# Eight-batch Mamba scan, adapter mixture, grouped attention and gated state pipeline

A Trainium2 kernel in raw Bass, and a series of changes to it. Each change is traced through the code, then its result is given.

Each engine runs one program in which `merged` interleaves two streams unit by unit: stream A runs the Mamba block for batch `b + 1`, and stream B runs the later layers for batch `b`. Within stream A, sixteen units `(c, h)` alternate between two `hb` buffers: Pool writes the scan input, ScalarE writes `dA`, VectorE scans and multiplies by `Cb`, Pool sums the four slices in place, and TensorE accumulates the result over `h` in `PA[0]` or `PA[2]`. Stream B uses PSUM banks 3 to 7 and reuses regions such as `heads`, `outs` and `turns` under several names. Counting semaphores order the engines inside an iteration. Between iterations `ended` drains each compute engine, and `next_phase` clears the counters and raises `phase`.

## The inputs

The reference program's inputs, by name, type and shape:

~~~text
x: float32 [8, 256, 256]
ctx_768: float32 [8, 256, 192]
L0_attn_ln_g: float32 [256]
L0_attn_ln_b: float32 [256]
L0_attn_W_in: float32 [256, 1024]
L0_attn_conv_w: float32 [512, 4]
L0_attn_conv_b: float32 [512]
L0_attn_W_xp: float32 [512, 33]
L0_attn_W_dt: float32 [1, 512]
L0_attn_b_dt: float32 [512]
L0_attn_A_log: float32 [512, 16]
L0_attn_D: float32 [512]
L0_attn_W_out: float32 [512, 256]
L0_xattn_Wv: float32 [128, 256]
L0_xattn_bv: float32 [128]
L0_xattn_Wt: float32 [128, 192]
L0_xattn_bt: float32 [128]
L0_ffn_Wg: float32 [4, 256]
L0_ffn_bg: float32 [4]
L0_ffn_Wi: float32 [1024, 256]
L0_ffn_Wo: float32 [256, 1024]
L0_ffn_A: float32 [4, 4, 256]
L0_ffn_B: float32 [4, 1024, 4]
L1_attn_Wq: float32 [1024, 256]
L1_attn_Wk: float32 [256, 256]
L1_attn_Wv: float32 [256, 256]
L1_attn_Wo: float32 [256, 1024]
L1_attn_qA: float32 [8, 256]
L1_attn_qB: float32 [1024, 8]
L1_attn_kA: float32 [8, 256]
L1_attn_kB: float32 [256, 8]
L1_attn_vA: float32 [8, 256]
L1_attn_vB: float32 [256, 8]
L1_attn_oA: float32 [8, 1024]
L1_attn_oB: float32 [256, 8]
L1_xattn_ln1_g: float32 [256]
L1_xattn_ln1_b: float32 [256]
L1_xattn_ln2_g: float32 [192]
L1_xattn_ln2_b: float32 [192]
L1_xattn_Wq: float32 [256, 256]
L1_xattn_bq: float32 [256]
L1_xattn_Wk: float32 [192, 256]
L1_xattn_bk: float32 [256]
L1_xattn_Wv: float32 [192, 256]
L1_xattn_bv: float32 [256]
L1_xattn_Wo: float32 [256, 256]
L1_xattn_bo: float32 [256]
L1_ffn_wf: float32 [256, 256]
L1_ffn_uf: float32 [256, 256]
L1_ffn_bf: float32 [256]
L1_ffn_wi: float32 [256, 256]
L1_ffn_ui: float32 [256, 256]
L1_ffn_bi: float32 [256]
L1_ffn_wc: float32 [256, 256]
L1_ffn_uc: float32 [256, 256]
L1_ffn_bc: float32 [256]
L1_ffn_wo: float32 [256, 256]
L1_ffn_uo: float32 [256, 256]
L1_ffn_bo: float32 [256]
L1_ffn_in_c: float32 [256]
~~~

## The kernel

This version passes the check below. Parts that the changes do not touch are left out, as marked.

~~~python
from contextlib import ExitStack
import numpy as np
import concourse.bass as bass
from concourse import mybir
F32 = mybir.dt.float32
ALU = mybir.AluOpType
ACT = mybir.ActivationFunctionType
AX = mybir.AxisListType.X
P = 128
NB, S, D = 8, 256, 256
T = S // P
KD = D // P
CTX = 192
CTX2 = CTX - P
DI, NS, TAPS = 512, 16, 4
EC = DI // P
HN = 4
VH = 128
NE, RK = 4, 4
NLOW = NE * RK
FF = 1024
FC = FF // P
NQ, NKV, HD = 16, 4, 64
GH = NQ // NKV
HH = HD // 2
LORA = 8
LSCALE = 2.0
E2 = 256
EPS = 1e-5
BIG = 1e8
UH = NS // HN
UNITS = [(c, h) for c in range(EC) for h in range(UH)]
NA = 25
NB_UNITS = 49
AFTER = {0: [0], 1: [1], 2: [2], 3: [3], 5: [4], 8: [5], 9: [6], 10: [7], 11: [8], 12: [9], 13: [10], 14: [11], 17: [12], 20: [13], 23: [14],
         26: [15], 29: [16], 32: [17], 35: [18], 37: [19], 38: [20], 40: [21], 42: [22], 43: [23], 44: [24]}
ORDER = [x for b in range(NB_UNITS) for x in [("B", b)] + [("A", a) for a in AFTER.get(b, [])]]
assert [u for n, u in ORDER if n == "A"] == list(range(NA))
COUNTED = """
loads_mamba loads_rest prep_pool prep_halves prep_act prep_pe prep_evac
dve_own act_own pool_own
a_x a_var a_rstd a_norm a_xnT_ps a_xnT a_in_ps a_tap a_conv a_z_tanh a_silu_z a_xc_tanh a_xc
a_xpj_ps a_xpj a_store a_B a_C a_dtl_ps a_u a_ln a_dt a_dtx a_dA a_dBx a_scan a_hC a_pairs a_four a_y_ps a_gated a_out_ps
a1_norm
b_var b_rstd b_ctx b_cxT_ps b_cxT b_tT_ps b_tT b_xT_ps b_xT b_vT_ps b_vT b_ss_ps b_ss b_rn b_diag b_row_ps b_dots_ps
b1_norm
f_xT_ps f_xT f_gl_ps f_exp f_exp_in f_low f_lowT_ps f_lowT f_wdiag f_w_ps f_wrow f_z1_ps f_z2_ps f_r f_h f_out_ps
f1_norm
t_xT_ps t_xT t_k_ps t_rot t_kro t_kT t_v_ps t_v t_q_ps t_ro t_qT0 t_qT1 t_qT2 t_qT3 t_s_ps t_max t_p t_pT_ps t_pT t_o_ps t_o t_oT_ps t_oT
t_out_ps t1_norm
c_norm c2_norm c_xT_ps c_xT c_x2T_ps c_x2T c_q_ps c_q c_k_ps c_k c_v_ps c_v c_s_ps c_max c_p
c_pT_ps c_pT c_ctx_ps c_ctx c_out_ps c_x4b c_res c1_norm
l_xT_ps l_xT l_g_ps l_u_ps l_tanh l_state l_xw_ps l_xw l_kept e_load_w0 e_load_w1 e_load_x0 e_load_x1
e_cu_ps e_sum e_tanh e_var e_rstd e_norm e_store
""".split()
NORMS = {"a": ("a", 1), "a1": ("a", 2), "b1": ("b", 1), "f1": ("b", 2), "t1": ("b", 3), "c2": ("b", 4), "c": ("b", 5), "c1": ("b", 6)}
class Own:
    def __init__(self, eng, sem):
        self.eng, self.sem, self.n = eng, sem, 0
    def did(self, ins):
        ins.then_inc(self.sem, 1)
        self.n += 1
    def wait(self):
        self.eng.wait_ge(self.sem, self.n)
    def link(self, ins):
        self.did(ins)
        self.wait()
def build(nc, A, out):
    with ExitStack() as ctx:
        def sb(name, shape):
            return ctx.enter_context(nc.sbuf_tensor(name, shape, F32))
        phase = ctx.enter_context(nc.semaphore("phase"))
        arrived = ctx.enter_context(nc.semaphore("arrived"))
        s = {n: ctx.enter_context(nc.semaphore(n)) for n in COUNTED}
        numbers = sorted(x.num for x in s.values())
        assert numbers == list(range(numbers[0], numbers[-1] + 1))
        bank = [ctx.enter_context(nc.psum_tensor(f"bank{i}", [P, 512], F32)) for i in range(8)]
        scratch = nc.dram_tensor("xpj_scratch", (2 * NS + 1, S), F32, kind="Internal").ap()
        kept_x = nc.dram_tensor("kept_x", (NB, P, T * D), F32, kind="Internal").ap()
        kept_w = nc.dram_tensor("kept_w", (NB, P, T * D), F32, kind="Internal").ap()
# ... lines 81 to 88 left out
        w_i = sb("w_i", [P, KD, FF]); w_o = sb("w_o", [P, FC, D]); prio = sb("prio", [P, NE])
        w_q = sb("w_q", [P, KD, NQ * HD]); w_k = sb("w_k", [P, KD, NKV * HD]); w_v = sb("w_v", [P, KD, NKV * HD])
        w_ao = sb("w_ao", [P, 8, D])
        cs = sb("cs", [P, 4, S])
# ... lines 93 to 96 left out
        w_ho = sb("w_ho", [P, KD, D]); u_ho = sb("u_ho", [P, KD, D]); b_ho = sb("b_ho", [P, D]); in_c = sb("in_c", [P, KD])
        ident = sb("ident", [P, P]); ones = sb("ones", [P, P]); neghalf = sb("neghalf", [P, 16])
        scans = sb("scans", [P, 4 * HN, S])
        heads = sb("heads", [P, 12, S])
        outs = sb("outs", [P, 8, S])
        turns = sb("turns", [P, 8, S])
        lora_ao = outs[0:LORA, 0:4, :].rearrange("p a b -> p (a b)")
        qb = outs[0:LORA, 4:8, :].rearrange("p a b -> p (a b)")
        lora_a = heads[0:LORA, 0:3, :]
        kb, vb, obm = heads[0:LORA, 3, :], heads[0:LORA, 4, :], heads[0:LORA, 5, :]
        x0 = sb("x0", [P, T, D])
        conv = sb("conv", [P, EC, S]); zg = sb("zg", [P, EC, S]); xc = sb("xc", [P, EC, S])
        xpj = sb("xpj", [2 * NS + 1, S]); dt = sb("dt", [P, EC, S]); dtx = conv
        Bb = sb("Bb", [P, NS, S]); Cb = sb("Cb", [P, NS, S])
        dA = [scans[:, i * HN:(i + 1) * HN, :] for i in range(2)]
        hb = [scans[:, (2 + i) * HN:(3 + i) * HN, :] for i in range(2)]
        zdt = hb[0]
        udt = tz = hb[1]
        xn = xT_free = Cb[:, 0:2, :]
        xnT = Cb[:, 2:4, :]
        res = dtx[:, 0:2, :]
        x1 = sb("x1", [P, T, D])
        x2 = sb("x2", [P, T, D]); x3 = sb("x3", [P, T, D]); x4 = x2; x5 = x3
        xT = sb("xT", [P, KD, S]); cx = sb("cx", [P, T, CTX]); cxT = sb("cxT", [P, 2, S])
        sq, rscale = outs[:, 0:2, :], outs[:, 2:4, :]
        tT, vT = outs[:, 4, :], outs[:, 5, :]
        ss = sb("ss", [P, 4]); rn = sb("rn", [P, 4]); diag = sb("diag", [P, 2, T, P])
        sm = sb("sm", [P, 12, T, NE]); sc2 = sb("sc2", [P, 8, T])
        low = sb("low", [P, 2, T, NLOW])
        lowT, wrow = heads[0:NLOW, 0:2, :], heads[:, 2:4, :]
        r1 = heads[:, 4:8, :].rearrange("p (j a) s -> p j a s", j=2)
        r2 = heads[:, 8:12, :].rearrange("p (j a) s -> p j a s", j=2)
        hT = turns
        rot = turns[:, 0:4, :].rearrange("p (j a) s -> p j a s", j=2)
        rot2 = turns[:, 4:8, :].rearrange("p (j a) s -> p j a s", j=2)
        ro = outs[:, 4:8, :].rearrange("p (j a) s -> p j a s", j=2)
        kT = heads[:, 0:4, :]
        qT = heads[:, 4:12, :].rearrange("p (g j) s -> p g j s", g=NKV)
        v1 = sb("v1", [P, T, NKV, HD + 1])
        nmax = sb("nmax", [P, 4, T]);
        pe_ = turns[:, 0:4, :].rearrange("p (j a) s -> p j a s", j=2)
        pT = turns[:, 4:8, :].rearrange("p (j a) s -> p j a s", j=2)
        rs = sb("rs", [P, 2, T, 2])
        ob = outs[:, :, :].rearrange("p (t a) (h d) -> p t (a h) d", t=T, d=HD)
        oT = heads[:, 4:12, :]
        x1n, x4b, x2n = turns[:, 2:4, :], turns[:, 6:8, :], outs[:, 6:8, 0:CTX]
        x2T = cxT
        q1, k1, v1x, cT = outs[:, 0:2, :], outs[:, 2:4, :], outs[:, 4:6, :], outs[:, 6:8, :]
        sums = sb("sums", [P, T]); rsum = sb("rsum", [P, T])
        tg = heads[:, 0:6, :].rearrange("p (g k) s -> p g k s", g=3)
        ug = heads[:, 6:10, :].rearrange("p (g k) s -> p g k s", g=2)
        xw = heads[:, 10:12, :].rearrange("p a s -> p (a s)")
        state = sb("state", [P, KD, S])
        cu = x1[:, :, :].rearrange("p a s -> p (a s)")
        XS = Bb[:, :, :].rearrange("p (b t) s -> p b (t s)", t=T)
        XW = Cb[:, :, :].rearrange("p (b t) s -> p b (t s)", t=T)
# ... lines 153 to 156 left out
        def stats(dve, own, src, tag):
            ln_st = ln_sts[tag in ("a", "a1")]
            for t in range(T):
                own.did(dve.bn_stats(ln_st[:, t, :], src[:, t, :]))
            own.wait()
            for t in range(T):
                own.did(dve.bn_aggr(ln_mv[tag][:, t, :], ln_st[:, t, :]))
            own.wait()
            dve.tensor_scalar(ln_var[tag][:, :], ln_mv[tag][:, :, 1], EPS, None, ALU.add).then_inc(s[NORMS[tag][0] + "_var"], 1)
        def rstd(pool, tag):
            pool.wait_ge(s[NORMS[tag][0] + "_var"], NORMS[tag][1])
            pool.tensor_tensor(ln_rs[tag][:, :], ln_var[tag][:, :], neghalf[:, 0:T], ALU.pow).then_inc(s[NORMS[tag][0] + "_rstd"], 1)
        def normal(dve, src, dst, tag):
            dve.wait_ge(s[NORMS[tag][0] + "_rstd"], NORMS[tag][1])
            for t in range(T):
                dve.tensor_scalar(dst[:, t, :], src[:, t, :], ln_mv[tag][:, t, 0:1], ln_rs[tag][:, t:t + 1],
                                  ALU.subtract, ALU.mult).then_inc(s[tag + "_norm"], 1)
        def turn(pe, src, bk, sem):
            for k in range(KD):
                for t in range(T):
                    last = pe.transpose(bk[:, k * S + t * P:k * S + t * P + P], src[:, t, k * P:(k + 1) * P], ident[:, :])
            last.then_inc(s[sem], 1)
        def mm(pe, o, pairs, start=True):
            n = len(pairs)
            for i, (l, r) in enumerate(pairs):
                last = pe.matmul(o, l, r, start=(start and i == 0), stop=(i == n - 1), skip_group_check=True)
            return last
        def flat(ap):
            return ap.rearrange("p a b -> p (a b)")
        PA = bank[0:3]
        def a_sp(sp, b):
            yield 0
            sp.dma_start(x0[:, :, :], A["x"][bass.ds(b, 1), :, :].rearrange("a (t p) d -> p (a t) d", p=P)).then_inc(s["a_x"], 16)
            yield 3
            sp.wait_ge(s["a_xpj"], 1)
            sp.dma_start(scratch, xpj[:, :]).then_inc(s["a_store"], 16)
            sp.wait_ge(s["a_store"], 16)
            sp.dma_start(Bb[:, :, :], scratch[0:NS, :].partition_broadcast(P)).then_inc(s["a_B"], 16)
            sp.dma_start(Cb[:, :, :], scratch[NS:2 * NS, :].partition_broadcast(P)).then_inc(s["a_C"], 16)
        def a_dve(dve, own):
            yield 0
# ... lines 198 to 224 left out
            yield 4
            dve.wait_ge(s["a_u"], 1)
            dve.wait_ge(s["a_xc"], EC)
            own.link(dve.tensor_scalar(flat(conv[:, :, :]), flat(udt[:, :, :]), 1.0, 1.0, ALU.add, ALU.subtract))
            own.link(dve.tensor_tensor(flat(conv[:, :, :]), flat(udt[:, :, :]), flat(conv[:, :, :]), ALU.subtract))
            dve.wait_ge(s["a_ln"], 1)
            own.link(dve.tensor_tensor(flat(conv[:, :, :]), flat(conv[:, :, :]), flat(dt[:, :, :]), ALU.add))
            dve.scalar_tensor_tensor(flat(dt[:, :, :]), flat(zdt[:, :, :]), 0.0, flat(conv[:, :, :]), ALU.max, ALU.add).then_inc(s["a_dt"], 1)
            dve.wait_ge(s["a_dt"], 1)
            dve.tensor_tensor(flat(dtx[:, :, :]), flat(dt[:, :, :]), flat(xc[:, :, :]), ALU.mult).then_inc(s["a_dtx"], 1)
            for u, (c, h) in enumerate(UNITS):
                yield 6 + u
                H = hb[u % 2]
                dve.wait_ge(s["a_dA"], u + 1)
                dve.wait_ge(s["a_dBx"], u + 1)
                dve.tensor_tensor_scan(flat(H[:, :, :]), flat(dA[u % 2][:, :, :]), flat(H[:, :, :]), 0.0, ALU.mult, ALU.add).then_inc(s["a_scan"], 1)
                dve.wait_ge(s["a_scan"], u + 1)
                if u == 0:
                    dve.wait_ge(s["a_C"], 16)
                dve.tensor_tensor(flat(H[:, :, :]), flat(H[:, :, :]), flat(Cb[:, h * HN:(h + 1) * HN, :]), ALU.mult).then_inc(s["a_hC"], 1)
                if h == 1 and c >= 1:
                    skip(dve, own, c - 1)
            yield 23
            skip(dve, own, EC - 1)
            yield 24
            dve.wait_ge(s["a_out_ps"], 1)
            own.link(dve.scalar_tensor_tensor(flat(res[:, :, :]), flat(x0[:, :, :]), 2.0, PA[1][:, :], ALU.mult, ALU.add))
            stats(dve, own, res, "a1")
            normal(dve, res, x1, "a1")
        def skip(dve, own, c):
            dve.wait_ge(s["a_y_ps"], UH * (c + 1))
            own.link(dve.scalar_tensor_tensor(xc[:, c, :], xc[:, c, :], d_skip[:, c:c + 1], [PA[0], PA[2]][c % 2][:, 0:S], ALU.mult, ALU.add))
            dve.tensor_tensor(zg[:, c, :], xc[:, c, :], zg[:, c, :], ALU.mult).then_inc(s["a_gated"], 1)
        def a_pool(pool, own):
            yield 0
            rstd(pool, "a")
            yield 5
            pool.wait_ge(s["a_dtx"], 1)
            pool.wait_ge(s["a_B"], 16)
            def four(u):
                H = hb[u % 2]
                pool.wait_ge(s["a_hC"], u + 1)
                pool.tensor_tensor(H[:, 0:2, :], H[:, 0:2, :], H[:, 2:4, :], ALU.add).then_inc(s["a_pairs"], 1)
                pool.wait_ge(s["a_pairs"], u + 1)
                pool.tensor_tensor(H[:, 0, :], H[:, 0, :], H[:, 1, :], ALU.add).then_inc(s["a_four"], 1)
            for u, (c, h) in enumerate(UNITS):
                yield 5 + u
                if u >= 2:
                    pool.wait_ge(s["a_y_ps"], u - 1)
                pool.tensor_tensor(hb[u % 2][:, :, :], dtx[:, c:c + 1, :].to_broadcast([P, HN, S]), Bb[:, h * HN:(h + 1) * HN, :],
                                   ALU.mult).then_inc(s["a_dBx"], 1)
                if u >= 1:
                    four(u - 1)
            yield 5 + len(UNITS)
            four(len(UNITS) - 1)
            yield 24
            rstd(pool, "a1")
        def a_act(act, own):
            yield 0
            act.wait_ge(s["a_xnT_ps"], 1)
            for k in range(KD):
                act.activation(xnT[:, k, :], PA[0][:, k * S:(k + 1) * S], ACT.Identity, bias=ln_b[:, k:k + 1],
                               scale=ln_g[:, k:k + 1]).then_inc(s["a_xnT"], 1)
            yield 1
            for j in range(2):
                act.wait_ge(s["a_in_ps"], j + 1)
                for i in range(2):
                    e = 2 * j + i
                    act.activation(conv[:, e, :], PA[1 + j][:, i * S:(i + 1) * S], ACT.Identity, bias=conv_bh[:, e:e + 1],
                                   scale=conv_wh[:, e, TAPS - 1:TAPS]).then_inc(s["a_tap"], 1)
            yield 2
            for j in range(2):
                act.wait_ge(s["a_in_ps"], j + 3)
                act.activation(flat(tz[:, 2 * j:2 * j + 2, :]), [PA[0], PA[1]][j][:, :], ACT.Tanh).then_inc(s["a_z_tanh"], 1)
            for e in range(EC):
                act.wait_ge(s["a_conv"], e + 1)
                act.activation(xc[:, e, :], conv[:, e, :], ACT.Tanh).then_inc(s["a_xc_tanh"], 1)
            yield 3
            act.wait_ge(s["a_xpj_ps"], 1)
            act.activation(xpj[:, :], PA[2][0:2 * NS + 1, 0:S], ACT.Copy).then_inc(s["a_xpj"], 1)
            yield 4
            act.wait_ge(s["a_dtl_ps"], 1)
            for c in range(EC):
                own.did(act.activation(zdt[:, c, :], PA[0][:, 0:S], ACT.Identity, bias=b_dt[:, c:c + 1], scale=w_dt[:, c:c + 1]))
            own.wait()
            own.link(act.activation(flat(udt[:, :, :]), flat(zdt[:, :, :]), ACT.Abs))
            act.activation(flat(udt[:, :, :]), flat(udt[:, :, :]), ACT.Exp, scale=-1.0).then_inc(s["a_u"], 1)
            act.wait_ge(s["a_u"], 1)
            act.activation(flat(dt[:, :, :]), flat(udt[:, :, :]), ACT.Ln, bias=1.0).then_inc(s["a_ln"], 1)
            yield 5
            act.wait_ge(s["a_dt"], 1)
            for u, (c, h) in enumerate(UNITS):
                yield 5 + u
                if u >= 2:
                    act.wait_ge(s["a_scan"], u - 1)
                for j in range(HN):
                    n = h * HN + j
                    ins = act.activation(dA[u % 2][:, j, 1:S], dt[:, c, 1:S], ACT.Exp, scale=a_neg[:, c, n:n + 1])
                ins.then_inc(s["a_dA"], 1)
        def a_pe(pe):
            yield 0
            pe.wait_ge(s["a_norm"], T)
            turn(pe, xn, PA[0], "a_xnT_ps")
            yield 1
            pe.wait_ge(s["a_xnT"], KD)
            for j, bk in enumerate([PA[1], PA[2], PA[0], PA[1]]):
                yield 1 + j // 2
                if j == 3:
                    pe.wait_ge(s["a_conv"], 2)
                for i in range(2):
                    e = 2 * j + i
                    last = mm(pe, bk[:, i * S:(i + 1) * S], [(w_in[:, k, e * P:(e + 1) * P], xnT[:, k, :]) for k in range(KD)])
                last.then_inc(s["a_in_ps"], 1)
            yield 3
            pe.wait_ge(s["a_xc"], EC)
            mm(pe, PA[2][0:2 * NS + 1, 0:S], [(w_xp[:, c, :], xc[:, c, :]) for c in range(EC)]).then_inc(s["a_xpj_ps"], 1)
            yield 4
            pe.wait_ge(s["a_xpj"], 1)
            pe.wait_ge(s["a_silu_z"], 1)
            mm(pe, PA[0][:, 0:S], [(ones[2 * NS:2 * NS + 1, :], xpj[2 * NS:2 * NS + 1, :])]).then_inc(s["a_dtl_ps"], 1)
            yield 7
            pe.wait_ge(s["a_u"], 1)
            for u, (c, h) in enumerate(UNITS):
                yield 7 + u
                pe.wait_ge(s["a_four"], u + 1)
                if h == 0 and c >= 2:
                    pe.wait_ge(s["a_gated"], c - 1)
                pe.matmul([PA[0], PA[2]][c % 2][:, 0:S], ident[:, :], hb[u % 2][:, 0, :], start=(h == 0),
                          stop=(h == UH - 1)).then_inc(s["a_y_ps"], 1)
            yield 23
            pe.wait_ge(s["a_gated"], EC)
            pe.wait_ge(s["a_silu_z"], 2)
            for t in range(T):
                last = mm(pe, PA[1][:, t * D:(t + 1) * D], [(zg[:, c, t * P:(t + 1) * P], w_out[:, c, :]) for c in range(EC)])
            last.then_inc(s["a_out_ps"], 1)
        def r_sp(sp, b):
            yield 0
            sp.dma_start(cx[:, :, :], A["ctx"][bass.ds(b, 1), :, :].rearrange("a (t p) d -> p (a t) d", p=P)).then_inc(s["b_ctx"], 16)
            yield 14
            sp.wait_ge(s["t_kro"], 2)
            for g in range(NKV):
                for half in range(2):
                    for i in range(2):
                        r = 64 * i + HH * half
                        sp.dma_start(kT[r:r + HH, g, :], ro[HH * g:HH * (g + 1), 0, half, :]).then_inc(s["t_kT"], 16)
            for g in range(NKV):
                yield 14 + g // 2
                sp.wait_ge(s["t_ro"], 2 * g + 2)
                for j in range(GH):
                    for half in range(2):
                        r = 64 * (j % 2) + HH * half
                        sp.dma_start(qT[r:r + HH, g, j // 2, :], ro[HH * j:HH * (j + 1), (g + 1) % 2, half, :]).then_inc(s[f"t_qT{g}"], 16)
        def b_pe(pe):
            b3, b4, b5, b6, b7 = bank[3:8]
            yield 0
            pe.wait_ge(s["b_ctx"], 16)
            for t in range(T):
                pe.transpose(b3[:, t * P:(t + 1) * P], cx[:, t, 0:P], ident[:, :])
            for t in range(T):
                last = pe.transpose(b3[0:CTX2, S + t * P:S + (t + 1) * P], cx[:, t, P:CTX], ident[:, :])
            last.then_inc(s["b_cxT_ps"], 1)
            turn(pe, x1, b5, "b_xT_ps")
            yield 1
            pe.wait_ge(s["b_cxT"], 2)
            mm(pe, b4[:, 0:S], [(wt0[:, 0, :], cxT[:, 0, :]), (wt0[0:CTX2, 1, :], cxT[0:CTX2, 1, :])]).then_inc(s["b_tT_ps"], 1)
            pe.wait_ge(s["b_xT"], 1)
            mm(pe, b6[:, 0:S], [(wv0[:, k, :], xT[:, k, :]) for k in range(KD)]).then_inc(s["b_vT_ps"], 1)
# ... lines 392 to 401 left out
            pe.wait_ge(s["b_diag"], T)
            mm(pe, b7[:, 0:S], [(ones[:, :], diag[:, 0, :, :].rearrange("p a b -> p (a b)"))]).then_inc(s["b_row_ps"], 1)
        def b_act(act, own):
            b3, b4, b5, b6, b7 = bank[3:8]
            yield 0
            act.wait_ge(s["b_cxT_ps"], 1)
            act.activation(cxT[:, 0, :], b3[:, 0:S], ACT.Copy).then_inc(s["b_cxT"], 1)
            act.activation(cxT[0:CTX2, 1, :], b3[0:CTX2, S:2 * S], ACT.Copy).then_inc(s["b_cxT"], 1)
            act.wait_ge(s["b_xT_ps"], 1)
            act.activation(flat(xT[:, :, :]), b5[:, :], ACT.Copy).then_inc(s["b_xT"], 1)
# ... lines 412 to 418 left out
        def b_dve(dve, own):
# ... lines 420 to 424 left out
            for t in range(T):
                dve.tensor_scalar(diag[:, 0, t, :], ident[:, :], rn[:, 2 + t:3 + t], None, ALU.mult).then_inc(s["b_diag"], 1)
            yield 3
            dve.wait_ge(s["b_row_ps"], 1)
# ... lines 429 to 436 left out
        def b_pool(pool, own):
            yield 2
            pool.wait_ge(s["b_ss"], 1)
            pool.tensor_tensor(rn[:, :], ss[:, :], neghalf[:, 0:4], ALU.pow).then_inc(s["b_rn"], 1)
            yield 3
            rstd(pool, "b1")
        FB = bank[5:8]
        def f_pe(pe):
# ... lines 445 to 453 left out
            def base(j):
                if j >= 3:
                    pe.wait_ge(s["f_r"], 2 * (j - 3) + 2)
                for i in range(2):
                    f = 2 * j + i
                    for k in range(KD):
                        pe.matmul(FB[j % 3][:, i * S:(i + 1) * S], w_i[:, k, f * P:(f + 1) * P], xT[:, k, :],
                                  start=(i == 0 and k == 0), stop=False, skip_group_check=True)
            def lora(j, slot):
                if slot == 1:
                    pe.wait_ge(s["f_r"], 2 * j + 1)
                for i in range(2):
                    f = 2 * j + i
                    last = pe.matmul(FB[j % 3][:, i * S:(i + 1) * S], w_b[:, f * P:(f + 1) * P], lowT[:, slot, :],
                                     start=False, stop=(slot == 1), skip_group_check=True)
                last.then_inc(s[["f_z1_ps", "f_z2_ps"][slot]], 1)
# ... lines 470 to 477 left out
            pe.wait_ge(s["f_wdiag"], 4)
            mm(pe, b4[:, :], [(ones[:, :], diag[:, :, :, :].rearrange("p a b c -> p (a b c)"))]).then_inc(s["f_w_ps"], 1)
            pe.wait_ge(s["f_lowT"], 1)
            for j in range(FC // 2 + 1):
# ... lines 482 to 489 left out
            for t in range(T):
                for f in range(FC):
                    if t == 0 and f % 2 == 0:
                        pe.wait_ge(s["f_h"], f // 2 + 1)
                    last = pe.matmul(b3[:, t * D:(t + 1) * D], hT[:, f, t * P:(t + 1) * P], w_o[:, f, :], start=(f == 0), stop=(f == FC - 1))
            last.then_inc(s["f_out_ps"], 1)
        def f_act(act, own):
            b3, b4, b5, b6, b7 = bank[3:8]
# ... lines 498 to 508 left out
        def f_dve(dve, own):
# ... lines 510 to 514 left out
            def wide(col):
                return sc2[:, col, :].unsqueeze(2).to_broadcast(per)
            def tile_of(x):
                return x.unsqueeze(1).to_broadcast(per)
# ... lines 519 to 545 left out
            for i in range(2):
                for t in range(T):
                    dve.tensor_scalar(diag[:, i, t, :], ident[:, :], sc2[:, 3 + 2 * i, t:t + 1], None, ALU.mult).then_inc(s["f_wdiag"], 1)
            yield 8
            dve.wait_ge(s["f_wrow"], 1)
# ... lines 551 to 558 left out
            yield 12
            dve.wait_ge(s["f_out_ps"], 1)
            own.link(dve.tensor_tensor(flat(x3[:, :, :]), b3[:, :], flat(x2[:, :, :]), ALU.add))
            stats(dve, own, x3, "f1")
            normal(dve, x3, x3, "f1")
        def f_pool(pool, own):
            yield 8
            for j in range(FC // 2):
                yield 8 + j
                pool.wait_ge(s["f_r"], 2 * j + 2)
                pool.tensor_tensor(flat(hT[:, 2 * j:2 * j + 2, :]), r1[:, j % 2, :, :].rearrange("p a b -> p (a b)"),
                                   r2[:, j % 2, :, :].rearrange("p a b -> p (a b)"), ALU.add).then_inc(s["f_h"], 1)
            yield 12
            rstd(pool, "f1")
        SB, TB, OB = [bank[3], bank[4]], [bank[5], bank[6]], bank[7]
        NH = NQ
        def t_pe(pe):
            b3, b4, b5, b6, b7 = bank[3:8]
            yield 13
            pe.wait_ge(s["f1_norm"], T)
            turn(pe, x3, b5, "t_xT_ps")
            yield 14
            pe.wait_ge(s["t_xT"], 1)
            for i in range(2):
                last = mm(pe, b3[:, i * S:(i + 1) * S], [(w_k[:, k, i * P:(i + 1) * P], xT[:, k, :]) for k in range(KD)])
            last.then_inc(s["t_k_ps"], 1)
            for t in range(T):
                last = mm(pe, b4[:, t * S:(t + 1) * S], [(xT[:, k, t * P:(t + 1) * P], w_v[:, k, :]) for k in range(KD)])
            last.then_inc(s["t_v_ps"], 1)
            for g in range(NKV):
                yield 14 + g // 2
                bk = [b5, b6][g % 2]
                if g >= 2:
                    pe.wait_ge(s["t_rot"], 2 * (g - 1) + 2)
                for i in range(2):
                    f = 2 * g + i
                    last = mm(pe, bk[:, i * S:(i + 1) * S], [(w_q[:, k, f * P:(f + 1) * P], xT[:, k, :]) for k in range(KD)])
                last.then_inc(s["t_q_ps"], 1)
            yield 16
            pe.wait_ge(s["t_kT"], 16 * 4 * NKV)
            pe.wait_ge(s["t_rot"], 2 * NKV + 2)
            pe.wait_ge(s["t_v"], 1)
            def scores(h):
                g, pair, r = h // GH, (h % GH) // 2, 64 * (h % 2)
                if h % GH == 0:
                    pe.wait_ge(s[f"t_qT{g}"], 16 * 8)
                if h >= 2:
                    pe.wait_ge(s["t_p"], 2 * (h - 1))
                for t in range(T):
                    last = pe.matmul(SB[h % 2][:, t * S:(t + 1) * S], qT[r:r + HD, g, pair, t * P:(t + 1) * P], kT[r:r + HD, g, :],
                                     start=True, stop=True)
                last.then_inc(s["t_s_ps"], 1)
            def turned(h):
                pe.wait_ge(s["t_p"], 2 * h + 2)
                if h >= 2:
                    pe.wait_ge(s["t_pT"], h - 1)
                for k in range(2):
                    for t in range(T):
                        last = pe.transpose(TB[h % 2][:, k * S + t * P:k * S + (t + 1) * P], pe_[:, h % 2, t, k * P:(k + 1) * P], ident[:, :])
                last.then_inc(s["t_pT_ps"], 1)
            def values(h):
                g = h // GH
                pe.wait_ge(s["t_pT"], h + 1)
                if h >= 2 and h % 2 == 0:
                    pe.wait_ge(s["t_o"], h // 2)
                for t in range(T):
                    o = (t * 2 + h % 2) * (HD + 1)
                    for k in range(2):
                        last = pe.matmul(OB[:, o:o + HD + 1], pT[:, h % 2, k, t * P:(t + 1) * P], v1[:, k, g, :], start=(k == 0), stop=(k == 1))
                last.then_inc(s["t_o_ps"], 1)
            for i in range(NH + 3):
                yield 16 + i
# ... lines 631 to 636 left out
            yield 35
            pe.wait_ge(s["t_o"], NH // 2)
            for c in range(8):
                bk = [b3, b4, b5, b6][(c // 2) % 4]
# ... lines 641 to 643 left out
                if c % 2 == 1:
                    last.then_inc(s["t_oT_ps"], 1)
            yield 36
            pe.wait_ge(s["t_oT"], 4)
            for t in range(T):
                last = mm(pe, b7[:, t * D:(t + 1) * D], [(oT[:, c, t * P:(t + 1) * P], w_ao[:, c, :]) for c in range(8)])
            last.then_inc(s["t_out_ps"], 1)
        def t_act(act, own):
            b3, b4, b5, b6, b7 = bank[3:8]
            yield 13
            act.wait_ge(s["t_xT_ps"], 1)
            act.activation(flat(xT[:, :, :]), b5[:, :], ACT.Copy).then_inc(s["t_xT"], 1)
            yield 14
            act.wait_ge(s["t_v_ps"], 1)
            act.activation(v1[:, :, :, 0:HD], b4[:, :].rearrange("p (t g d) -> p t g d", t=T, g=NKV), ACT.Copy).then_inc(s["t_v"], 1)
            yield 16
            act.wait_ge(s["t_ro"], 2 * NKV)
            for h in range(NH):
                yield 16 + h
                act.wait_ge(s["t_max"], h + 1)
                if h >= 2:
                    act.wait_ge(s["t_pT_ps"], h - 1)
                for t in range(T):
                    act.activation(pe_[:, h % 2, t, :], SB[h % 2][:, t * S:(t + 1) * S], ACT.Exp, bias=nmax[:, h % 4, t:t + 1]).then_inc(s["t_p"], 1)
            yield 35
            for j in range(4):
                act.wait_ge(s["t_oT_ps"], j + 1)
                act.activation(flat(oT[:, 2 * j:2 * j + 2, :]), [b3, b4, b5, b6][j][:, :], ACT.Copy).then_inc(s["t_oT"], 1)
        def t_dve(dve, own):
            b3, b4, b5, b6, b7 = bank[3:8]
            yield 14
            def rope(src, table, i, n):
                pair = src[:, :].rearrange("p (a b) -> p a b", a=2)
                if n >= 2:
                    dve.wait_ge(s["t_kro"], 2)
                    if n >= 3:
                        dve.wait_ge(s["t_ro"], 2 * (n - 2))
                dve.tensor_tensor(rot[:, i, :, :], pair, cs[:, table:table + 2, :], ALU.mult).then_inc(s["t_rot"], 1)
                for half in range(2):
                    last = dve.tensor_tensor(rot2[:, i, half, :], pair[:, half, :], cs[:, table + 1 - half, :], ALU.mult)
                last.then_inc(s["t_rot"], 1)
            dve.wait_ge(s["t_k_ps"], 1)
            rope(b3, 0, 0, 0)
            for g in range(NKV):
                yield 14 + g // 2
                dve.wait_ge(s["t_q_ps"], g + 1)
                rope([b5, b6][g % 2], 2, (g + 1) % 2, g + 1)
            yield 16
            dve.wait_ge(s["t_ro"], 2 * NKV)
            def pT_out(h):
                dve.wait_ge(s["t_pT_ps"], h + 1)
                if h >= 2:
                    dve.wait_ge(s["t_o_ps"], h - 1)
                dve.tensor_copy(pT[:, h % 2, :, :].rearrange("p a b -> p (a b)"), TB[h % 2][:, :]).then_inc(s["t_pT"], 1)
            def weigh(p):
                if p == 0:
                    for g in range(NKV):
                        dve.wait_ge(s[f"t_qT{g}"], 16 * 8)
                dve.wait_ge(s["t_o_ps"], 2 * p + 2)
                if p >= 2:
                    dve.wait_ge(s["t_o"], p - 1)
                o = OB[:, 0:4 * (HD + 1)].rearrange("p (t h d) -> p t h d", t=T, h=2)
                own.link(dve.reciprocal(rs[:, p % 2, :, :], o[:, :, :, HD]))
                dve.tensor_tensor(ob[:, :, 2 * p:2 * p + 2, :], o[:, :, :, 0:HD],
                                  rs[:, p % 2, :, :].unsqueeze(3).to_broadcast([P, T, 2, HD]), ALU.mult).then_inc(s["t_o"], 1)
            for i in range(NH + 3):
                yield 16 + i
                if i < NH:
                    dve.wait_ge(s["t_s_ps"], i + 1)
                    if i >= 4:
                        dve.wait_ge(s["t_p"], 2 * (i - 3))
                    dve.tensor_reduce(nmax[:, i % 4, :], SB[i % 2][:, :].rearrange("p (t k) -> p t k", t=T), AX, ALU.max,
                                      negate=True).then_inc(s["t_max"], 1)
                if 1 <= i <= NH:
                    pT_out(i - 1)
                if i >= 4 and i % 2 == 0:
                    weigh((i - 4) // 2)
            yield 36
            dve.wait_ge(s["t_out_ps"], 1)
            own.link(dve.tensor_tensor(flat(x4[:, :, :]), b7[:, :], flat(x3[:, :, :]), ALU.add))
            stats(dve, own, x4, "t1")
            normal(dve, x4, x4, "t1")
        def t_pool(pool, own):
            yield 14
            for n in range(NKV + 1):
                yield 14 if n < 3 else 15
                i = n % 2
                pool.wait_ge(s["t_rot"], 2 * n + 2)
                if n >= 2:
                    pool.wait_ge(s["t_kT"], 16 * 4 * NKV)
                    if n >= 3:
                        pool.wait_ge(s[f"t_qT{n - 3}"], 16 * 8)
                sem = s["t_kro"] if n == 0 else s["t_ro"]
                pool.tensor_tensor(ro[:, i, 0, :], rot[:, i, 0, :], rot[:, i, 1, :], ALU.subtract).then_inc(sem, 1)
                pool.tensor_tensor(ro[:, i, 1, :], rot2[:, i, 0, :], rot2[:, i, 1, :], ALU.add).then_inc(sem, 1)
            yield 36
            rstd(pool, "t1")
# ... lines 741 to 852 left out
        def c_pool(pool, own):
            yield 37
            rstd(pool, "c2")
            rstd(pool, "c")
            pool.wait_ge(s["t1_norm"], T)
            pool.tensor_tensor(x4b[:, :, :], x4[:, :, :], b_o1[:, :].unsqueeze(1).to_broadcast([P, T, D]), ALU.add).then_inc(s["c_x4b"], 1)
            yield 45
            rstd(pool, "c1")
        GB = [bank[3], bank[4], bank[6]]
# ... lines 862 to 899 left out
        def l_dve(dve, own):
            yield 47
            dve.wait_ge(s["l_tanh"], 2)
            own.did(dve.scalar_tensor_tensor(flat(ug[:, 0, :, :]), flat(tg[:, 0, :, :]), 1.0, flat(state[:, :, :]), ALU.add, ALU.mult))
            dve.wait_ge(s["l_tanh"], 6)
            own.link(dve.scalar_tensor_tensor(flat(ug[:, 1, :, :]), flat(tg[:, 1, :, :]), 1.0, flat(tg[:, 2, :, :]), ALU.add, ALU.mult))
            dve.wait_ge(s["l_u_ps"], 1)
            dve.scalar_tensor_tensor(flat(state[:, :, :]), flat(ug[:, 0, :, :]), 0.5, flat(ug[:, 1, :, :]), ALU.mult, ALU.add).then_inc(s["l_state"], 1)
        def l_sp(sp, b):
            yield 46
            sp.wait_ge(s["c1_norm"], T)
            sp.dma_start(kept_x[bass.ds(b, 1), :, :].rearrange("a p n -> p (a n)"), flat(x5[:, :, :])).then_inc(s["l_kept"], 16)
            yield 48
            sp.wait_ge(s["l_xw"], 1)
            sp.dma_start(kept_w[bass.ds(b, 1), :, :].rearrange("a p n -> p (a n)"), xw[:, :]).then_inc(s["l_kept"], 16)
            sp.wait_ge(s["l_kept"], 32)
        FOLDS = []
# ... lines 917 to 923 left out
        def whole(x):
            return x if isinstance(x, bass.AP) else x[tuple([slice(None)] * len(x.shape))]
        FIRST = [(w_in, "w_in"), (w_xp, "w_xp"), (w_out, "w_out"), (conv_w, "conv_w"), (conv_b, "conv_b"), (ln_g, "ln_g"), (ln_b, "ln_b"),
                 (w_dt, "w_dt"), (b_dt, "b_dt"), (a_log, "a_log"), (d_skip, "d_skip")]
        REST = [(whole(x), name) for x, name in [
# ... lines 929 to 936 left out
        ROWS = [(b_gl, "b_gl"), (b_v1, "b_v1"), (b_o1, "b_o1"), (b_ho, "b_ho")]
        N_FIRST, N_REST = 16 * len(FIRST), 16 * (len(REST) + len(ROWS))
        def ended(eng, n):
            eng.drain().then_inc(arrived, 1)
            eng.wait_ge(phase, n)
        def next_phase(sp):
            sp.wait_ge(arrived, 4)
            sp.sem_clear(range(numbers[0], numbers[-1] + 1))
            sp.sem_clear(arrived)
            sp.sem_inc(phase, 1)
        def merged(order, mamba, rest):
            streams = {"A": chained(mamba), "B": chained(rest)}
            at = {k: next(g, 999) for k, g in streams.items()}
            for name, unit in order:
                while at[name] <= unit:
                    at[name] = next(streams[name], 999)
        def chained(parts):
            for g in parts:
                yield from g
        ONLY_A = [("A", u) for u in range(NA)]
        ONLY_B = [("B", u) for u in range(NB_UNITS)]
        def program(eng, parts_a, parts_b):
            with eng.Fori(0, NB - 1) as b:
                merged(ORDER, parts_a(b + 1), parts_b(b))
                ended(eng, b + 2)
            merged(ONLY_B, [], parts_b(NB - 1))
            ended(eng, NB + 1)
        block = ctx.enter_context(nc.Block())
        @block.sync
        def _(sp):
            for dst, name in FIRST:
                sp.dma_start(dst[tuple([slice(None)] * len(dst.shape))], A[name]).then_inc(s["loads_mamba"], 16)
            gen = a_sp(sp, 0)
            next(gen)
# ... lines 971 to 993 left out
        def _(pool):
# ... lines 995 to 998 left out
            for i in range(2):
                pool.memset(dA[i][:, :, 0:1], 0.0).then_inc(s["prep_pool"], 1)
            pool.memset(v1[:, :, :, HD:HD + 1], 1.0).then_inc(s["prep_pool"], 1)
            own.wait()
            pool.affine_select(out=ident[:, :], in_=ident[:, :], compare_op=ALU.not_equal, fill=1.0, base=0, pattern=[[-1, P]],
# ... lines 1004 to 1006 left out
            def parts_a(b):
                return [a_pool(pool, Own(pool, s["pool_own"]))]
            def parts_b(b):
                own = Own(pool, s["pool_own"])
                return [b_pool(pool, own), f_pool(pool, own), t_pool(pool, own), c_pool(pool, own)]
# ... lines 1012 to 1099 left out
def arrays_of(i):
    def t(a):
        return np.ascontiguousarray(a)
    def kp(a):
        return t(a.reshape(-1, P, a.shape[1]).transpose(1, 0, 2))
    def cp(a):
        return t(a.reshape(-1, P).T)
    def eo(a, heads):
        return t(a.reshape(heads // GH, GH, HH, 2, -1).transpose(0, 3, 1, 2, 4).reshape(heads * HD, -1))
    xp = i["L0_attn_W_xp"]
# ... lines 1110 to 1117 left out
    return {
# ... lines 1119 to 1126 left out
        "prio": np.tile(np.arange(NE, 0, -1, dtype=np.float32), (P, 1)),
# ... lines 1128 to 1130 left out
        "ob": t(i["L1_attn_oB"].T), "cs": t(np.tile(cs, (GH, 1, 1))),
# ... lines 1132 to 1140 left out
def kernel(**inputs):
    import concourse.bacc as _bacc
    from concourse.bass_utils import run_bass_kernel_spmd as _run
    nc = _bacc.Bacc("TRN2", target_bir_lowering=False, num_devices=1)
    arrays = {f"in_{k}": np.ascontiguousarray(v) for k, v in arrays_of({k: np.asarray(v) for k, v in inputs.items()}).items()}
    A = {k[3:]: nc.dram_tensor(k, v.shape, F32, kind="ExternalInput").ap() for k, v in arrays.items()}
    out = nc.dram_tensor("out", (NB, S, D), F32, kind="ExternalOutput").ap()
    build(nc, A, out)
    r = _run(nc, [arrays], core_ids=[0])
    return r.results[0]["out"]
~~~

## The check

Each version is built for the chip and then run in the instruction-level simulator with its race detector on. The run must end, and the outputs must be finite and agree with the reference within bounds. A version can fail by a data race (a PSUM bank conflict among them), a semaphore race, a deadlock, NaN or inf, wrong values, a read of memory that it has not written, or a refusal by the build. The simulator fills memory that was never written with NaN and refuses most reads of bytes that still belong to an earlier tile.

## Change 1, to the kernel above

~~~diff
--- before.py
+++ after.py
@@ -46,7 +46,7 @@
 b1_norm
 f_xT_ps f_xT f_gl_ps f_exp f_exp_in f_low f_lowT_ps f_lowT f_wdiag f_w_ps f_wrow f_z1_ps f_z2_ps f_r f_h f_out_ps
 f1_norm
-t_xT_ps t_xT t_k_ps t_rot t_kro t_kT t_v_ps t_v t_q_ps t_ro t_qT0 t_qT1 t_qT2 t_qT3 t_s_ps t_max t_p t_pT_ps t_pT t_o_ps t_o t_oT_ps t_oT
+t_zero t_xT_ps t_xT t_k_ps t_rot t_kro t_kT t_v_ps t_v t_q_ps t_ro t_qT0 t_qT1 t_qT2 t_qT3 t_s_ps t_max t_p t_pT_ps t_pT t_o_ps t_o t_oT_ps t_oT
 t_out_ps t1_norm
 c_norm c2_norm c_xT_ps c_xT c_x2T_ps c_x2T c_q_ps c_q c_k_ps c_k c_v_ps c_v c_s_ps c_max c_p
 c_pT_ps c_pT c_ctx_ps c_ctx c_out_ps c_x4b c_res c1_norm
@@ -110,6 +110,7 @@
         Bb = sb("Bb", [P, NS, S]); Cb = sb("Cb", [P, NS, S])
         dA = [scans[:, i * HN:(i + 1) * HN, :] for i in range(2)]
         hb = [scans[:, (2 + i) * HN:(3 + i) * HN, :] for i in range(2)]
+        yh = sb("yh", [P, 2, S])
         zdt = hb[0]
         udt = tz = hb[1]
         xn = xT_free = Cb[:, 0:2, :]
@@ -130,7 +131,8 @@
         rot = turns[:, 0:4, :].rearrange("p (j a) s -> p j a s", j=2)
         rot2 = turns[:, 4:8, :].rearrange("p (j a) s -> p j a s", j=2)
         ro = outs[:, 4:8, :].rearrange("p (j a) s -> p j a s", j=2)
-        kT = heads[:, 0:4, :]
+        diag_cols = diag[:, :, :, :].rearrange("p a b c -> p a (b c)")
+        kz = [[heads[:, g, :] for g in range(NKV)], [cxT[:, 0, :], cxT[:, 1, :], diag_cols[:, 0, :], diag_cols[:, 1, :]]]
         qT = heads[:, 4:12, :].rearrange("p (g j) s -> p g j s", g=NKV)
         v1 = sb("v1", [P, T, NKV, HD + 1])
         nmax = sb("nmax", [P, 4, T]);
@@ -242,11 +244,11 @@
                 if u == 0:
                     dve.wait_ge(s["a_C"], 16)
                 dve.tensor_tensor(flat(H[:, :, :]), flat(H[:, :, :]), flat(Cb[:, h * HN:(h + 1) * HN, :]), ALU.mult).then_inc(s["a_hC"], 1)
-                if h == 1 and c >= 1:
+                if h == 2 and c >= 1:
                     skip(dve, own, c - 1)
-            yield 23
+            yield 24
             skip(dve, own, EC - 1)
-            yield 24
+            yield 25
             dve.wait_ge(s["a_out_ps"], 1)
             own.link(dve.scalar_tensor_tensor(flat(res[:, :, :]), flat(x0[:, :, :]), 2.0, PA[1][:, :], ALU.mult, ALU.add))
             stats(dve, own, res, "a1")
@@ -264,20 +266,22 @@
             def four(u):
                 H = hb[u % 2]
                 pool.wait_ge(s["a_hC"], u + 1)
+                if u >= 2:
+                    pool.wait_ge(s["a_y_ps"], u - 1)
                 pool.tensor_tensor(H[:, 0:2, :], H[:, 0:2, :], H[:, 2:4, :], ALU.add).then_inc(s["a_pairs"], 1)
                 pool.wait_ge(s["a_pairs"], u + 1)
-                pool.tensor_tensor(H[:, 0, :], H[:, 0, :], H[:, 1, :], ALU.add).then_inc(s["a_four"], 1)
+                pool.tensor_tensor(yh[:, u % 2, :], H[:, 0, :], H[:, 1, :], ALU.add).then_inc(s["a_four"], 1)
             for u, (c, h) in enumerate(UNITS):
                 yield 5 + u
                 if u >= 2:
-                    pool.wait_ge(s["a_y_ps"], u - 1)
+                    four(u - 2)
+                    pool.wait_ge(s["a_four"], u - 1)
                 pool.tensor_tensor(hb[u % 2][:, :, :], dtx[:, c:c + 1, :].to_broadcast([P, HN, S]), Bb[:, h * HN:(h + 1) * HN, :],
                                    ALU.mult).then_inc(s["a_dBx"], 1)
-                if u >= 1:
-                    four(u - 1)
-            yield 5 + len(UNITS)
-            four(len(UNITS) - 1)
-            yield 24
+            for u in range(len(UNITS) - 2, len(UNITS)):
+                yield 5 + u + 2
+                four(u)
+            yield 25
             rstd(pool, "a1")
         def a_act(act, own):
             yield 0
@@ -342,16 +346,16 @@
             pe.wait_ge(s["a_xpj"], 1)
             pe.wait_ge(s["a_silu_z"], 1)
             mm(pe, PA[0][:, 0:S], [(ones[2 * NS:2 * NS + 1, :], xpj[2 * NS:2 * NS + 1, :])]).then_inc(s["a_dtl_ps"], 1)
-            yield 7
+            yield 8
             pe.wait_ge(s["a_u"], 1)
             for u, (c, h) in enumerate(UNITS):
-                yield 7 + u
+                yield 8 + u
                 pe.wait_ge(s["a_four"], u + 1)
                 if h == 0 and c >= 2:
                     pe.wait_ge(s["a_gated"], c - 1)
-                pe.matmul([PA[0], PA[2]][c % 2][:, 0:S], ident[:, :], hb[u % 2][:, 0, :], start=(h == 0),
+                pe.matmul([PA[0], PA[2]][c % 2][:, 0:S], ident[:, :], yh[:, u % 2, :], start=(h == 0),
                           stop=(h == UH - 1)).then_inc(s["a_y_ps"], 1)
-            yield 23
+            yield 24
             pe.wait_ge(s["a_gated"], EC)
             pe.wait_ge(s["a_silu_z"], 2)
             for t in range(T):
@@ -366,7 +370,7 @@
                 for half in range(2):
                     for i in range(2):
                         r = 64 * i + HH * half
-                        sp.dma_start(kT[r:r + HH, g, :], ro[HH * g:HH * (g + 1), 0, half, :]).then_inc(s["t_kT"], 16)
+                        sp.dma_start(kz[i][g][r:r + HH, :], ro[HH * g:HH * (g + 1), 0, half, :]).then_inc(s["t_kT"], 16)
             for g in range(NKV):
                 yield 14 + g // 2
                 sp.wait_ge(s["t_ro"], 2 * g + 2)
@@ -596,16 +600,17 @@
                 last.then_inc(s["t_q_ps"], 1)
             yield 16
             pe.wait_ge(s["t_kT"], 16 * 4 * NKV)
+            pe.wait_ge(s["t_zero"], 3)
             pe.wait_ge(s["t_rot"], 2 * NKV + 2)
             pe.wait_ge(s["t_v"], 1)
             def scores(h):
-                g, pair, r = h // GH, (h % GH) // 2, 64 * (h % 2)
+                g, pair = h // GH, (h % GH) // 2
                 if h % GH == 0:
                     pe.wait_ge(s[f"t_qT{g}"], 16 * 8)
                 if h >= 2:
                     pe.wait_ge(s["t_p"], 2 * (h - 1))
                 for t in range(T):
-                    last = pe.matmul(SB[h % 2][:, t * S:(t + 1) * S], qT[r:r + HD, g, pair, t * P:(t + 1) * P], kT[r:r + HD, g, :],
+                    last = pe.matmul(SB[h % 2][:, t * S:(t + 1) * S], qT[:, g, pair, t * P:(t + 1) * P], kz[h % 2][g],
                                      start=True, stop=True)
                 last.then_inc(s["t_s_ps"], 1)
             def turned(h):
@@ -671,6 +676,11 @@
                 act.activation(flat(oT[:, 2 * j:2 * j + 2, :]), [b3, b4, b5, b6][j][:, :], ACT.Copy).then_inc(s["t_oT"], 1)
         def t_dve(dve, own):
             b3, b4, b5, b6, b7 = bank[3:8]
+            yield 13
+            dve.wait_ge(s["f_out_ps"], 1)
+            dve.memset(heads[HD:P, 0:4, :], 0.0).then_inc(s["t_zero"], 1)
+            dve.memset(cxT[0:HD, :, :], 0.0).then_inc(s["t_zero"], 1)
+            dve.memset(diag[0:HD, :, :, :], 0.0).then_inc(s["t_zero"], 1)
             yield 14
             def rope(src, table, i, n):
                 pair = src[:, :].rearrange("p (a b) -> p a b", a=2)
~~~

The change writes the scan's head sums to a new buffer `yh` one unit later, and has `scores` contract all 128 partitions against zero-padded keys in `kz`. Two things are to be checked: whether every step of `a_dve` and `a_pool`, through `yield 25`, falls on a unit that `merged` is given, and whether `heads`, `cxT` and `diag` have no pending reader when the `t_zero` memsets write them.

`NA = 25` is unchanged, so the `assert` on `ORDER` fixes A units at 0 to 24, and `ONLY_A` covers the same range. `merged` resumes a stream only `while at[name] <= unit`. In `a_dve`, unit 24 now issues `skip(dve, own, EC - 1)`, and the generator then stops at `yield 25`. In `a_pool` the last two `four` calls come at 21 and 22, and `rstd(pool, "a1")` stands behind `yield 25`. Since 25 <= 24 is false, neither tail is ever issued, and `normal(dve, res, x1, "a1")`, which fills `x1`, is lost.

At unit 0 `b_pe` issues `turn(pe, x1, b5, "b_xT_ps")` with no wait on `a1_norm`. Nothing blocks it, so four transposes copy never-written `x1` into all 512 columns of `b5`.

The memsets follow `dve.wait_ge(s["f_out_ps"], 1)`. The Trainium skill's TensorE page says matmuls complete in program order, so the earlier matmul reads of `cxT` and `diag` have ended. The memset of `heads` starts at partition 64, above `lowT`; it overlaps `wrow`, which `f_dve` awaits earlier on VectorE's own queue, and `f_out_ps` comes after every `f_h` and so after every `f_r`. For the readers printed, that place holds, but the simulator's NaN fill reaches `b5` through `x1`.

Verdict: it produces NaN or inf.

Result: the version produced NaN or inf.

~~~text
NonfiniteError: bank5 has 65536 nan elements, 100%
~~~

## Change 2, to the kernel above

~~~diff
--- before.py
+++ after.py
@@ -40,7 +40,7 @@
 loads_mamba loads_rest prep_pool prep_halves prep_act prep_pe prep_evac
 dve_own act_own pool_own
 a_x a_var a_rstd a_norm a_xnT_ps a_xnT a_in_ps a_tap a_conv a_z_tanh a_silu_z a_xc_tanh a_xc
-a_xpj_ps a_xpj a_store a_B a_C a_dtl_ps a_u a_ln a_dt a_dtx a_dA a_dBx a_scan a_hC a_pairs a_four a_y_ps a_gated a_out_ps
+a_xpj_ps a_xpj a_store a_B a_C a_dtl_ps a_u a_ln a_dt a_dtx a_dA a_dBx a_scan a_hC a_y_ps a_gated a_out_ps
 a1_norm
 b_var b_rstd b_ctx b_cxT_ps b_cxT b_tT_ps b_tT b_xT_ps b_xT b_vT_ps b_vT b_ss_ps b_ss b_rn b_diag b_row_ps b_dots_ps
 b1_norm
@@ -261,22 +261,12 @@
             yield 5
             pool.wait_ge(s["a_dtx"], 1)
             pool.wait_ge(s["a_B"], 16)
-            def four(u):
-                H = hb[u % 2]
-                pool.wait_ge(s["a_hC"], u + 1)
-                pool.tensor_tensor(H[:, 0:2, :], H[:, 0:2, :], H[:, 2:4, :], ALU.add).then_inc(s["a_pairs"], 1)
-                pool.wait_ge(s["a_pairs"], u + 1)
-                pool.tensor_tensor(H[:, 0, :], H[:, 0, :], H[:, 1, :], ALU.add).then_inc(s["a_four"], 1)
             for u, (c, h) in enumerate(UNITS):
                 yield 5 + u
                 if u >= 2:
                     pool.wait_ge(s["a_y_ps"], u - 1)
                 pool.tensor_tensor(hb[u % 2][:, :, :], dtx[:, c:c + 1, :].to_broadcast([P, HN, S]), Bb[:, h * HN:(h + 1) * HN, :],
                                    ALU.mult).then_inc(s["a_dBx"], 1)
-                if u >= 1:
-                    four(u - 1)
-            yield 5 + len(UNITS)
-            four(len(UNITS) - 1)
             yield 24
             rstd(pool, "a1")
         def a_act(act, own):
@@ -346,11 +336,13 @@
             pe.wait_ge(s["a_u"], 1)
             for u, (c, h) in enumerate(UNITS):
                 yield 7 + u
-                pe.wait_ge(s["a_four"], u + 1)
+                pe.wait_ge(s["a_hC"], u + 1)
                 if h == 0 and c >= 2:
                     pe.wait_ge(s["a_gated"], c - 1)
-                pe.matmul([PA[0], PA[2]][c % 2][:, 0:S], ident[:, :], hb[u % 2][:, 0, :], start=(h == 0),
-                          stop=(h == UH - 1)).then_inc(s["a_y_ps"], 1)
+                for j in range(HN):
+                    last = pe.matmul([PA[0], PA[2]][c % 2][:, 0:S], ident[:, :], hb[u % 2][:, j, :], start=(h == 0 and j == 0),
+                                     stop=(h == UH - 1 and j == HN - 1))
+                last.then_inc(s["a_y_ps"], 1)
             yield 23
             pe.wait_ge(s["a_gated"], EC)
             pe.wait_ge(s["a_silu_z"], 2)
~~~

The change drops the additions that `a_pool` made in `four` and has `a_pe` accumulate the four slices of `hb` in PSUM with identity matmuls. Two things are to be checked: whether the `start` and `stop` flags make one accumulation group of all sixteen matmuls per `c`, and whether `a_y_ps` keeps each `hb` buffer from being rewritten until all four of its slices are read.

Unit `(c, h)` issues `HN` = 4 matmuls, so one `c` has 4 × 4 = 16, all into columns 0 to 255 of one bank. `start` is true only at `h == 0 and j == 0`, and `stop` only at `h == UH - 1 and j == HN - 1`. By the Trainium skill's PSUM page the first clears the bank's written bits and overwrites, and later matmuls add. The bank alternates with `c % 2`, and for `c >= 2` the wait on `a_gated` for `c - 1` means `skip(c - 2)` has read it. Each `c` is one group.

`last.then_inc(s["a_y_ps"], 1)` sits on slice 3, still one increment per unit. The skill's TensorE page has matmuls finish in program order, so the increment follows all four reads. `a_pool` waits for `u - 1` before rewriting `hb[u % 2]`, which covers unit `u - 2`, that buffer's previous user.

VectorE multiplies all four slices before `a_hC`, which `a_pe` awaits as `u + 1`. `skip` waits for `UH * (c + 1)`, the close of group `c`.

Verdict: it passes the check.

Result: the version passed the check.

## Change 3, on top of change 2

This one passes the check and is taken as given; later changes start from it.

~~~diff
--- before.py
+++ after.py
@@ -261,6 +261,12 @@
             yield 5
             pool.wait_ge(s["a_dtx"], 1)
             pool.wait_ge(s["a_B"], 16)
+            def four(u):
+                H = hb[u % 2]
+                pool.wait_ge(s["a_hC"], u + 1)
+                pool.tensor_tensor(H[:, 0:2, :], H[:, 0:2, :], H[:, 2:4, :], ALU.add).then_inc(s["a_pairs"], 1)
+                pool.wait_ge(s["a_pairs"], u + 1)
+                pool.tensor_tensor(H[:, 0, :], H[:, 0, :], H[:, 1, :], ALU.add).then_inc(s["a_four"], 1)
             for u, (c, h) in enumerate(UNITS):
                 yield 5 + u
                 if u >= 2:
~~~

## Change 4, on top of change 3

~~~diff
--- before.py
+++ after.py
@@ -40,7 +40,7 @@
 loads_mamba loads_rest prep_pool prep_halves prep_act prep_pe prep_evac
 dve_own act_own pool_own
 a_x a_var a_rstd a_norm a_xnT_ps a_xnT a_in_ps a_tap a_conv a_z_tanh a_silu_z a_xc_tanh a_xc
-a_xpj_ps a_xpj a_store a_B a_C a_dtl_ps a_u a_ln a_dt a_dtx a_dA a_dBx a_scan a_hC a_y_ps a_gated a_out_ps
+a_xpj_ps a_xpj a_store a_B a_C a_dtl_ps a_u a_ln a_dt a_dtx a_dA a_dBx a_scan a_hC a_pairs a_four a_y_ps a_gated a_out_ps
 a1_norm
 b_var b_rstd b_ctx b_cxT_ps b_cxT b_tT_ps b_tT b_xT_ps b_xT b_vT_ps b_vT b_ss_ps b_ss b_rn b_diag b_row_ps b_dots_ps
 b1_norm
@@ -273,6 +273,10 @@
                     pool.wait_ge(s["a_y_ps"], u - 1)
                 pool.tensor_tensor(hb[u % 2][:, :, :], dtx[:, c:c + 1, :].to_broadcast([P, HN, S]), Bb[:, h * HN:(h + 1) * HN, :],
                                    ALU.mult).then_inc(s["a_dBx"], 1)
+                if u >= 1:
+                    four(u - 1)
+            yield 5 + len(UNITS)
+            four(len(UNITS) - 1)
             yield 24
             rstd(pool, "a1")
         def a_act(act, own):
~~~

The change adds `a_pairs` and `a_four` to `COUNTED` and has `a_pool` call `four` for every unit, adding slices of `hb` in place. Two things are to be checked: whether the writes of `four` to `hb` are ordered against the matmuls in `a_pe` so that each slice holds what they need, and whether the added waits on `a_hC` and `a_pairs` can always be met.

After VectorE multiplies `hb[u % 2]` by `Cb`, it raises `a_hC` to `u + 1`. Two engines wait for that same value. `a_pe` then reads slices 0 to 3 of the buffer in four matmuls, and `four(u)` then issues a Pool add that writes `H[:, 0:2, :]`. For `u = 0`, `four(0)` is called in iteration 1, before any `a_y_ps` wait. Later in the loop, the last such wait before `four(u - 1)` asks for `u - 1`, which covers units 0 to `u - 2` only. `a_four` has no waiter in `a_pe`. Nothing orders the write of slices 0 and 1 of `hb[0]` after the matmul that reads slice 0.

The added waits can all be met: VectorE gives 16 increments of `a_hC`, and Pool itself raises `a_pairs` before each wait on it.

The race can also cost values. If only the pair sums land before the matmuls read, PE counts slices 2 and 3 twice. The race detector stops at the unordered write before values are compared.

Verdict: it fails with a data race.

Result: the version failed with a data race.

~~~text
RaceCondition: Single-core race (core 0)
WRITE(scans) without proper synchronization with prior op READ(scans) which is PE instruction #26, but this WRITE is only synchronized with PE instructions through #25.
Prior Instruction I-2263 :  PE Matmult wait:S[a_hC]>=1 out=[dt.float32@bank0_set:[[512, 128], [1, 256]]] in=[dt.float32@scans_set+2048:[[4096, 128], [1, 256]], dt.float32@ident_set:[[128, 128], [1, 128]]] start_tensor_calc=True stop_tensor_calc=False tile_size=(128, 128) tile_position=(0, 0) 
Current Instruction I-311 :  PL TensorTensor wait:S[a_hC]>=1 out=[dt.float32@scans_set+2048:[[4096, 128], [1, 512]]] in=[dt.float32@scans_set+2048:[[4096, 128], [1, 512]], dt.float32@scans_set+2560:[[4096, 128], [1, 512]]] op=AluOpType.add  update:S[a_pairs]++1
~~~
